# A change to a kernel

A Trainium2 kernel in raw Bass. Each change is traced through the code before it is run; then its result is given, and at the end why.

## The kernel

This version passes the check below. Parts that the changes do not touch are left out, as marked.

~~~python
import concourse.bass as bass
from concourse import mybir
from collections import namedtuple
from contextlib import ExitStack
F32 = mybir.dt.float32
F16 = mybir.dt.float16
I32 = mybir.dt.int32
U32 = mybir.dt.uint32
U16 = mybir.dt.uint16
ALU = mybir.AluOpType
ACT = mybir.ActivationFunctionType
AX = mybir.AxisListType.X
DVE = mybir.EngineType.DVE
PE = mybir.EngineType.PE
# ... lines 15 to 17 left out
P = 128
# ... lines 19 to 31 left out
GB = 4
# ... lines 33 to 79 left out
def program(nc, a, out):
    LA = Edges("by_src", 50000, 191, 2, False)
    LB = Edges("by_dst", 50000, 0, 0, False)
    LF = Edges("by_ffn_dst", 65536, 96, 1, True)
    TMAX = LF.tiles
    whole = ExitStack()
    with whole:
        scopes = [0]
        spent = []
        def scope(ctx):
            scopes[0] += 1
            n = scopes[0]
            def sb(name, shape, dt=F32):
                return ctx.enter_context(nc.sbuf_tensor(f"{name}_{n}", shape, dt))
            def pb(name, shape, dt=F32):
                return ctx.enter_context(nc.psum_tensor(f"{name}_{n}", shape, dt))
            def sem(name):
                s = nc.alloc_semaphore(f"{name}_{n}")
                ctx.callback(spent.append, s)
                return s
            return sb, pb, sem
# ... lines 101 to 104 left out
        sb, _, sem = scope(whole)
# ... lines 106 to 109 left out
        def linker(eng, sem, base=0):
# ... lines 111 to 119 left out
        X = sb("X", [P, NT + 1, D])
        ident = sb("ident", [P, P])
        iota_row = sb("iota_row", [P, P])
        before = sb("before", [P, P])
# ... lines 124 to 126 left out
        list_dram = {e.name: nc.dram_tensor(f"list_{e.name}", [e.rows, e.width], F32, kind="Internal").ap()
# ... lines 128 to 202 left out
        def rank_scope(sb, pb, sem, e, psR, psT, psn, spare=None, like=None, work=None):
# ... lines 204 to 236 left out
        def rank_tables(link, v):
# ... lines 238 to 241 left out
            link(nc.vector.tensor_tensor(v["column"][:, :, :], iota16[:, 0:NT].unsqueeze(1).to_broadcast([P, NT, NT]),
                                         iota16[:, 0:NT].unsqueeze(2).to_broadcast([P, NT, NT]), ALU.is_equal))
# ... lines 244 to 252 left out
        def rank_edges(dve, link, e, v, dst, n, payload):
# ... lines 254 to 256 left out
            for b in range(NT):
                nc.vector.tensor_scalar(v["mask"][:, b, :], v["blk"][:, :], float(b), MEMBER, ALU.is_equal, ALU.mult).then_inc(v["masked"], 1)
# ... lines 259 to 362 left out
        def join_quarters(link, e, room, bits, got, there, with_ids):
            ID, DL, WT = planes[e.name]
# ... lines 365 to 376 left out
            link(nc.vector.tensor_scalar(DL[:, T], part, 1.0, None, ALU.subtract))
# ... lines 378 to 382 left out
            link(nc.vector.tensor_tensor(WT[:, T], bits[0].bitcast(F32), there[:, :, 1], ALU.add))
# ... lines 384 to 400 left out
        def pairs_into_tiles(link, e, sel):
            for c in range(4):
                m = nc.vector.tensor_scalar(sel[:, c, :], iota16[0:QUARTER, 0:e.whole], tile_of_pair[e.name][:, c:c + 1], None, ALU.is_equal)
# ... lines 404 to 416 left out
        def unpack(link, e, room, pieces, HV, extra=None, with_ids=None):
            ID, DL, _ = planes[e.name]
# ... lines 419 to 432 left out
            link(nc.vector.tensor_scalar(DL[:, T], part, 1.0, None, ALU.subtract))
        def setup():
            with ExitStack() as ctx:
                sb, pb, sem = scope(ctx)
# ... lines 437 to 442 left out
                psV = pb("psV", [P, 4, 512])
                psX = pb("psX", [P, 2, 512])
                psN, psB = psX[:, 0, :], psX[:, 1, :]
                psS = pb("psS", [P, 512])
                psQ = pb("psQ", [P, 512])
                ranked = rank_scope(sb, pb, sem, LA, [psV[:, r, :] for r in range(4)], psN, psS)
# ... lines 449 to 495 left out
                with nc.Block(no_gpsimd_drain=True) as block:
# ... lines 497 to 534 left out
                    def _(pool):
# ... lines 536 to 555 left out
                        for e in (LA, LB, LF):
                            ID, DL, WT = planes[e.name]
                            nc.gpsimd.memset(ID[:, e.tiles:], 0.0).then_inc(own, 1)
                            nc.gpsimd.memset(DL[:, e.tiles:], -1.0).then_inc(own, 1)
# ... lines 560 to 577 left out
                    def _(dve):
# ... lines 579 to 581 left out
                        link(nc.vector.tensor_copy(iota_row[:, :], ioti[:, 0:P]))
# ... lines 583 to 615 left out
                        def place(i, r):
                            n = r * FOUR if i is None else i * (2 * FOUR) + (2 * FOUR + r * FOUR)
                            for j in range(FOUR):
                                m = nc.vector.tensor_scalar(Pp[:, r, j, :], iota16[:, 0:P], la["pos"][:, col(n + j)], None, ALU.is_equal)
                            m.then_inc(placed_p, 1)
                            for j in range(FOUR):
                                for k in range(2):
                                    nc.vector.tensor_scalar(Pk[:, r, j, k, :], iota16[:, 0:P], la["pos"][:, col(n + j)], part_f[:, col(n + j), k],
                                                            ALU.is_equal, ALU.mult)
                            for j in range(FOUR):
                                m = nc.vector.tensor_scalar(Ot[:, r, j, :], iota16[:, 0:LA.tiles], la["tile"][:, col(n + j)], None, ALU.is_equal)
# ... lines 627 to 758 left out
        def dense(name, groups, rows, ln=True, got=None, front=None, first=None, col=None, W=None, scale=None, into=None,
# ... lines 760 to 763 left out
            with ExitStack() as ctx:
                sb, pb, sem = scope(ctx)
# ... lines 766 to 770 left out
                if turns:
# ... lines 772 to 774 left out
                    psT = pb("psT", [P, RB, 512])
                if W is not None:
                    RL = 3 if first is None else 2
                    psL = pb("psL", [P, RL, 512])
                if small is not None:
                    sW, sn, sout, sbias = small
                    HALF = 13
                    psG = pb("psG", [P, 2, 512])
# ... lines 783 to 788 left out
                if first is not None:
                    ats = sb("ats", [P, 4, KD, P])
                    psA = pb("psA", [P, 2, 512])
                    psY = pb("psY", [P, 2, 512])
# ... lines 793 to 1097 left out
        def edge_sum(name, e, table, W, acc, begin, AD, c, each=None):
            with ExitStack() as ctx:
                sb, pb, sem = scope(ctx)
                ID, DL, _ = planes[e.name]
                ids = sb("ids", [P, DEEP, EG], I32)
                G = sb("G", [P, DEEP, EG, W])
                S = sb("S", [P, GB, EG, P])
                psM = pb("psM", [P, EG, 512])
                St = sb("St", [P, GB, EG, P])
                z = sb("z", [P, EG, HEADS])
                psS = pb("psS", [P, 2, 512])
                psE = pb("psE", [P, 2, 64, 2 * HEADS])
# ... lines 1110 to 1121 left out
                with nc.Block() as block:
# ... lines 1123 to 1180 left out
                    def _(pe):
                        def turn(i, k0):
                            g = k0 % GB
                            hold(pe, s_ready, k0 + 1 if i is None else i * DEEP + (k0 + 1))
                            for j in range(EG):
                                m = nc.tensor.transpose(psS[:, k0 % 2, j * P:(j + 1) * P], S[:, g, j, :], ident[:, :])
# ... lines 1187 to 1196 left out
                        for j in range(EG):
                            nc.tensor.matmul(psM[:, j, 0:W], S[:, GB - 1, j, :], G[:, DEEP - 1, j, :], start=True, stop=True).then_inc(summed, 1)
# ... lines 1199 to 1203 left out
                            fetch(None, k, bl[k * EG:(k + 1) * EG])
                        def trip(i, last=False):
                            for g in range(ENDS if last else DEEP):
                                if g % GB == 0:
                                    _, bl = nc.values_load_multi_w_load_instructions(
                                        blk[e.name][0:1, bass.ds(i * TRIP + (g * EG + 3 * EG), U)], engines=[PE], min_val=0, max_val=NT - 1,
                                        skip_runtime_bounds_check_because="the chip clamps the block to the last one")
                                turn(i, g + 2)
                                pe.wait_ge(weighed, i * DEEP + (g + 1))
                                for j in range(EG):
                                    pe.wait_ge(added, i * TRIP + (g * EG + j + 1 + EG))
                                    nc.tensor.matmul(psM[:, j, 0:W], S[:, g % GB, j, :], G[:, g, j, :], start=True, stop=True).then_inc(summed, 1)
                                fetch(i, g + 2, bl[g % GB * EG:(g % GB + 1) * EG])
                        for i in range(trips - 1):
                            trip(i)
                        trip(trips - 1, last=True)
                    @block.vector
                    def _(dve):
                        def make_s(i, k0, j):
                            t = slice(k0 * EG + j, k0 * EG + j + 1) if i is None else bass.ds(i * TRIP + (k0 * EG + j), 1)
                            m = nc.vector.tensor_scalar(S[:, k0 % GB, j, :], iota_row[:, :], DL[:, t], None, ALU.is_equal)
                            if j == EG - 1:
                                m.then_inc(s_ready, 1)
                        def add_up(i, n0, b):
                            dve.wait_ge(summed, n0 + FREE + 1 if i is None else i * TRIP + (n0 + FREE + 1))
                            dve.wait_ge(added, n0 + EG if i is None else i * TRIP + (n0 + EG))
                            ab = acc[:, bass.ds(b, 1), 0:W].rearrange("p a d -> p (a d)")
                            nc.vector.tensor_tensor(ab, ab, psM[:, n0 % EG, 0:W], ALU.add).then_inc(added, 1)
                        def score(i, k0):
                            g = k0 % DEEP
                            gas = G[:, g, :, HEADS * c:HEADS * c + HEADS]
                            dve.wait_ge(fetched, k0 + 1 if i is None else i * DEEP + (k0 + 1))
                            there = (k0 // DEEP + 1) * (16 * EG)
                            dve.wait_ge(gathered[g], there if i is None else i * (16 * EG) + there)
                            nc.vector.tensor_tensor(z[:, :, :], gas, psE[:, k0 % 2, 0:EG, 0:HEADS], ALU.add).then_inc(z_step, 1)
                            dve.wait_ge(z_step, 2 * k0 + 1 if i is None else i * (2 * DEEP) + (2 * k0 + 1))
                            nc.vector.scalar_tensor_tensor(out=z[:, :, :], in0=z[:, :, :], scalar=SLOPE, in1=z[:, :, :], op0=ALU.mult, op1=ALU.max).then_inc(z_step, 1)
                            dve.wait_ge(z_step, 2 * k0 + 2 if i is None else i * (2 * DEEP) + (2 * k0 + 2))
                            nc.vector.tensor_tensor(z[:, :, :], z[:, :, :], psE[:, k0 % 2, 0:EG, HEADS:2 * HEADS], ALU.subtract).then_inc(scored, 1)
                        nc.vector.memset(S[:, GB - 1, :, :], 0.0)
                        nc.vector.memset(G[:, DEEP - 1, :, :], 0.0).then_inc(cleared, 1)
                        for k in range(AHEAD):
                            for j in range(EG):
                                make_s(None, k, j)
                        begin().then_inc(added, EG)
                        score(None, 0)
                        def trip(i, last=False):
                            for g in range(ENDS if last else DEEP):
                                if g % GB == 0:
                                    _, bl = nc.values_load_multi_w_load_instructions(
                                        blk[e.name][0:1, bass.ds(i * TRIP + g * EG, U)], engines=[DVE], min_val=0, max_val=NT - 1,
                                        skip_runtime_bounds_check_because="the chip clamps the block to the last one")
                                    if each is not None:
                                        each(i * 2 + g // GB)
                                dve.wait_ge(powered, i * DEEP + (g + 1))
                                if not on_act:
                                    gas = G[:, g, :, HEADS * c:HEADS * c + HEADS]
                                    gh = G[:, g, :, 0:HEADS * c].rearrange("p j (h c) -> p j h c", h=HEADS)
                                    nc.vector.tensor_tensor(gh, gh, gas.unsqueeze(3).to_broadcast([P, EG, HEADS, c]), ALU.mult).then_inc(weighed, 1)
                                for j in range(EG):
                                    add_up(i, g * EG + j, bl[g % GB * EG + j])
                                if not last or g + 1 < ENDS:
                                    score(i, g + 1)
                                for j in range(EG):
                                    make_s(i, g + AHEAD, j)
                        for i in range(trips - 1):
                            trip(i)
                        trip(trips - 1, last=True)
                        _, bl = nc.values_load_multi_w_load_instructions(
                            blk[e.name][0:1, done:done + EG], engines=[DVE], min_val=0, max_val=NT - 1,
                            skip_runtime_bounds_check_because="the chip clamps the block to the last one")
                        for j in range(EG):
                            add_up(None, done + j, bl[j])
        def tile_sum(name, e, table, W, acc, begin, job=None, each=None, later=None):
            PAIRS, TILES = e.tiles // U, e.whole // EG
            RG = RING // EG
            with ExitStack() as ctx:
                sb, pb, sem = scope(ctx)
                ID, DL, WT = planes[e.name]
                ids = sb("ids", [P, GB, EG], I32)
# ... lines 1284 to 1289 stand in the diff
                if job is not None:
                    HV = -(-job.e.tiles // 512)
                    HW = job.e.tiles // HV
                    Pp = sb("Pp", [P, 2 * EG, P], F16)
                    Pk = sb("Pk", [P, 2 * EG, 2, P], F16)
                    Ot = sb("Ot", [P, 2 * EG, job.e.tiles], F16)
                    none = sb("none", [P, HW], F16)
                    psV = pb("psV", [P, 2, HV, 512])
                    extra = sb("extra", [P, job.e.tiles, 1]) if job.extra is not None else None
                    back = sem("back")
                    room = flat[:, 0:4 * job.e.tiles]
                    by_tile_too = job.e is not LF
                    if by_tile_too:
                        c0 = 4 * job.e.tiles
                        sel = flat[0:QUARTER, c0:c0 + 4 * job.e.whole].rearrange("p (c t) -> p c t", c=4)
                        c0 += 4 * job.e.whole
                        apart = flat[0:QUARTER, c0:c0 + 4 * P].rearrange("p (c n) -> p c n", c=4)
                ids_ready, s_ready = sem("ids_ready"), sem("s_ready")
                placed_p, placed_t, scaled, moved = sem("placed_p"), sem("placed_t"), sem("scaled"), sem("moved")
                sorted_all, unpacked = sem("sorted_all"), sem("unpacked")
                planed, turned_ids, ids_apart, ids_there = sem("planed"), sem("turned_ids"), sem("ids_apart"), sem("ids_there")
                gathered = [sem(f"gathered{g}") for g in range(GB)]
                summed, added, cleared, landed = sem("summed"), sem("added"), sem("cleared"), sem("landed")
                FREE = (GB - 1) * EG
                if later is not None:
                    rows_t, w_own = later
                    psO = pb("psO", [P, 512])
                    own_t = sb("own_t", [P, KD, P])
                    own_copied, own_given, own_taken = sem("own_copied"), sem("own_given"), sem("own_taken")
                with nc.Block() as block:
                    @block.sync
                    def _(sp):
                        sp.sem_inc(landed, GB)
                        if job is not None and job.extra is not None:
                            sp.dma_start(extra[:, :, :], job.extra.rearrange("(p t) r -> p t r", p=P)).then_inc(back, 16)
                            sp.wait_ge(back, 16)
                        with sp.Fori(0, TILES // GB) as i:
                            for g in range(GB):
                                sp.wait_ge(gathered[g], i * (16 * EG) + 16 * EG)
                                sp.sem_inc(landed, 1)
                        for k in range(TILES // GB * GB, TILES):
                            sp.wait_ge(gathered[k % GB], (k // GB + 1) * (16 * EG))
                            sp.sem_inc(landed, 1)
                    @block.scalar
                    def _(act):
                        def take_ids(i, k0):
                            if i is None:
                                act.wait_ge(summed, k0 * EG + EG)
                                src = tile_ids[e.name][:, k0 * EG:k0 * EG + EG]
                            else:
                                act.wait_ge(summed, i * U + (k0 * EG + EG))
                                act.wait_ge(landed, i * GB + (k0 + 1))
                                src = tile_ids[e.name][:, bass.ds(i * U + k0 * EG, EG)]
                            nc.scalar.copy(ids[:, k0 % GB, :], src).then_inc(ids_ready, 1)
                        def pieces(n, ring):
                            act.wait_ge(placed_p, n + 1)
                            for k in range(2):
                                m = nc.scalar.activation(Pk[:, ring, k, :], Pp[:, ring, :], ACT.Copy, scale=job.piece(k, n))
                            m.then_inc(scaled, 1)
                        act.wait_ge(cleared, 1)
                        for k in range(AHEAD):
                            take_ids(None, k)
                        if job is not None:
                            for j in range(EG):
                                pieces(j, j)
                        def own_tile(n):
                            nc.scalar.copy(own_t[:, :, :], (rows_t[:, n, :, :] if isinstance(n, int) else rows_t[:, n, :, :].rearrange("p t k n -> p (t k) n"))).then_inc(own_copied, 1)
                        if later is not None:
                            own_tile(0)
                        with act.Fori(0, TILES // GB) as i:
                            for g in range(GB):
                                take_ids(i, g + AHEAD)
                                if g == 1 and later is not None:
                                    act.wait_ge(own_given, i + 1)
                                    own_tile(bass.ds(i + 1, 1))
                                if job is not None:
                                    for j in range(EG):
                                        pieces(i * U + (g * EG + EG + j), (g + 1) % 2 * EG + j)
                        if later is not None:
                            for n in range(TILES // GB + 1, PAIRS):
                                act.wait_ge(own_given, n)
                                own_tile(n)
                        if job is not None:
                            with act.Fori(TILES // GB, listing) as i:
                                for g in range(GB):
                                    for j in range(EG):
                                        pieces(i * U + (g * EG + EG + j), (g + 1) % 2 * EG + j)
                    @block.gpsimd
                    def _(pool):
                        def gather(k):
                            for j in range(EG):
                                pool.indirect_dma_start(G[:, k % RG * EG + j, :], None, table,
                                                        bass.IndirectOffsetOnAxis(ids[:, k % GB, j:j + 1], 0)).then_inc(gathered[k % GB], 16)
                        with pool.Fori(0, TILES // RG) as i:
                            for k in range(RG):
                                hold(pool, ids_ready, i * RG + (k + 1))
                                gather(k)
                        for k in range(TILES // RG * RG, TILES):
                            pool.wait_ge(ids_ready, k + 1)
                            gather(k)
                    @block.tensor
                    def _(pe):
                        def carry(n, ring):
                            pe.wait_ge(placed_t, n + 1)
                            pe.wait_ge(scaled, n + 1)
                            for k in range(2):
                                for v in range(HV):
                                    m = nc.tensor.matmul(psV[:, k, v, 0:HW], Pk[:, ring, k, :], Ot[:, ring, v * HW:(v + 1) * HW],
                                                         start=False, stop=False)
                            m.then_inc(moved, 1)
                        def bracket(first):
                            for k in range(2):
                                for v in range(HV):
                                    m = nc.tensor.matmul(psV[:, k, v, 0:HW], none[:, 0:P], none[:, :], start=first, stop=not first)
                            return m
                        def products(i, g, at, due, lists):
                            pe.wait_ge(s_ready, i * GB + (g + 1))
                            pe.wait_ge(landed, due[g])
                            for j in range(EG):
                                pe.wait_ge(added, i * U + (g * EG + j + 1 + EG))
                                nc.tensor.matmul(psM[:, j, 0:W], S[:, g, j, :], G[:, bass.ds(at[g * EG + j], 1), :].rearrange("p a w -> p (a w)"),
                                                 start=True, stop=True).then_inc(summed, 1)
                                if lists:
                                    carry(i * U + (g * EG + j), g % 2 * EG + j)
                        pe.sem_inc(summed, FREE)
                        pe.wait_ge(cleared, 1)
                        if job is not None:
                            bracket(True)
                        for j in range(EG):
                            nc.tensor.matmul(psM[:, j, 0:W], S[:, GB - 1, j, :], G[:, (GB - 1) * EG + j, :], start=True, stop=True).then_inc(summed, 1)
                        def trip(i, lists):
                            _, at = nc.values_load_multi_w_load_instructions(
                                slot[e.name][0:1, bass.ds(i * U, U)], engines=[PE], min_val=0, max_val=RING - 1,
                                skip_runtime_bounds_check_because="a tile's number modulo the ring")
                            _, due = nc.values_load_multi_w_load_instructions(
                                groups_due[e.name][0:1, bass.ds(i * GB, GB)], engines=[PE], min_val=GB + 1, max_val=GB + TILES,
                                skip_runtime_bounds_check_because="at least one group, at most all of them")
                            if later is not None:
                                pe.wait_ge(own_copied, i + 1)
                                pe.wait_ge(own_taken, i + 1)
                                for k in range(KD):
                                    m = nc.tensor.matmul(psO[:, 0:D], own_t[:, k, :], w_own[:, k, :],
                                                         start=(k == 0), stop=(k == KD - 1))
                                m.then_inc(own_given, 1)
                            for g in range(GB):
                                products(i, g, at, due, lists)
                        lists = PAIRS if job is None else listing
                        for i in range(lists):
                            trip(i, job is not None)
                        for i in range(lists, PAIRS):
                            trip(i, False)
                        if job is not None:
                            bracket(False).then_inc(sorted_all, 1)
                            if by_tile_too:
                                pe.wait_ge(planed, 1)
                                turn_ids(job.e, psM[:, 0, :]).then_inc(turned_ids, 1)
                                pe.wait_ge(ids_apart, 1)
# ... lines 1447 to 1458 stand in the diff
                            nc.vector.tensor_scalar(Pp[:, ring, :], iota16[:, 0:P], job.pos(n), None, ALU.is_equal).then_inc(placed_p, 1)
                            nc.vector.tensor_scalar(Ot[:, ring, :], iota16[:, 0:job.e.tiles], job.tile(n), None, ALU.is_equal).then_inc(placed_t, 1)
                        def add_up(i, n0, b):
                            dve.wait_ge(summed, n0 + FREE + 1 if i is None else i * U + (n0 + FREE + 1))
                            dve.wait_ge(added, n0 + EG if i is None else i * U + (n0 + EG))
                            ab = acc[:, bass.ds(b, 1), 0:W].rearrange("p a d -> p (a d)")
                            nc.vector.tensor_tensor(ab, ab, psM[:, n0 % EG, 0:W], ALU.add).then_inc(added, 1)
                        if job is not None:
                            nc.vector.memset(none[:, :], 0.0)
                        nc.vector.memset(S[:, GB - 1, :, :], 0.0)
                        nc.vector.memset(G[:, (GB - 1) * EG:GB * EG, :], 0.0).then_inc(cleared, 1)
                        for k in range(AHEAD):
                            for j in range(EG):
                                make_s(None, k, j)
                        begun = begin()
                        if begun is None:
                            dve.sem_inc(added, EG)
                        else:
                            begun.then_inc(added, EG)
                        if job is not None:
                            for j in range(EG):
                                place(j, j)
                            dve.sem_inc(moved, EG)
                        if later is not None:
                            dve.sem_inc(own_taken, 1)
                        def trip(i, lists):
                            _, bl = nc.values_load_multi_w_load_instructions(
                                blk[e.name][0:1, bass.ds(i * U, U)], engines=[DVE], min_val=0, max_val=NT - 1,
                                skip_runtime_bounds_check_because="the chip clamps the block to the last one")
                            if each is not None and later is None:
                                each(i)
                            for g in range(GB):
                                if g == 2 and later is not None:
                                    dve.wait_ge(own_given, i + 1)
                                    each(i, psO[:, 0:D]).then_inc(own_taken, 1)
                                for j in range(EG):
                                    add_up(i, g * EG + j, bl[g * EG + j])
                                    make_s(i, g + AHEAD, j)
                                    if lists:
                                        dve.wait_ge(moved, i * U + (g * EG + j + 1))
                                        place(i * U + (g * EG + EG + j), (g + 1) % 2 * EG + j)
                        lists = PAIRS if job is None else listing
                        for i in range(lists):
                            trip(i, job is not None)
                        for i in range(lists, PAIRS):
                            trip(i, False)
                        _, bl = nc.values_load_multi_w_load_instructions(
                            blk[e.name][0:1, e.tiles:e.tiles + EG], engines=[DVE], min_val=0, max_val=NT - 1,
                            skip_runtime_bounds_check_because="the chip clamps the block to the last one")
                        for j in range(EG):
                            add_up(None, e.tiles + j, bl[j])
                        if job is not None:
                            link = linker(dve, unpacked)
                            dve.wait_ge(sorted_all, 1)
                            dve.wait_ge(summed, e.tiles + FREE + EG)
                            if extra is not None:
                                dve.wait_ge(back, 16)
                            def ids_first():
                                dve.sem_inc(planed, 1)
                                pairs_into_tiles(link, job.e, sel)
                                dve.wait_ge(turned_ids, 1)
                                link(nc.vector.tensor_copy(apart, psM[0:QUARTER, 0, :].rearrange("p (c n) -> p c n", c=4)))
                                dve.sem_inc(ids_apart, 1)
                            unpack(link, job.e, room, [psV[:, k, :, 0:HW] for k in range(2)], HV, None if extra is None else extra[:, :, 0],
                                   ids_first if by_tile_too else None)
                            if by_tile_too:
                                dve.wait_ge(ids_there, 1)
                                link(nc.vector.tensor_copy(tile_ids[job.e.name][:, 0:job.e.whole], psM[:, 1, 0:job.e.whole]))
        def route(E, early=None, keep_rows=False):
            with ExitStack() as ctx:
                sb, pb, sem = scope(ctx)
                M8 = sb("M8", [P, NT, 8])
                I8 = sb("I8", [P, NT, 8], U32)
                If = sb("If", [P, NT, 8])
                dd = sb("dd", [P, NT, 1])
                ee = sb("ee", [P, NT, 1])
                sel = sb("sel", [P, 2, NT, 8])
                mask = sb("mask", [P, NT, 8])
                tot = sb("tot", [P, 8, NT])
                incl = sb("incl", [P, 8, NT])
# ... lines 1539 to 1558 left out
                psD = pb("psD", [P, 512])
# ... lines 1560 to 1562 left out
                psP = pb("psP", [P, 512])
                psC = pb("psC", [P, 512])
                best, found, chain, dready, eready = sem("best"), sem("found"), sem("chain"), sem("dready"), sem("eready")
                masked, counted = sem("masked"), sem("counted")
                with nc.Block(no_gpsimd_drain=True) as block:
                    @block.vector
                    def _(dve):
# ... lines 1570 to 1580 left out
                        io = iota_row[:, 0:8].unsqueeze(1).to_broadcast([P, NT, 8])
                        def bc(v):
                            return v.to_broadcast([P, NT, 8])
                        link(nc.vector.tensor_tensor(sel[:, 0, :, :], io, bc(If[:, :, 0:1]), ALU.is_equal))
                        link(nc.vector.tensor_tensor(sel[:, 1, :, :], io, bc(If[:, :, 1:2]), ALU.is_equal))
# ... lines 1586 to 1628 left out
                        for c in range(2):
                            nc.vector.tensor_tensor(in_tile[:, c, :, :], iota16[:, 0:NS].unsqueeze(1).to_broadcast([P, NT, NS]),
                                                    tile16[:, c, :].unsqueeze(2).to_broadcast([P, NT, NS]), ALU.is_equal).then_inc(tiled, 1)
# ... lines 1632 to 1636 left out
                        for c in range(2):
                            for t in range(0, NT, PB):
                                nc.vector.tensor_tensor(in_pos[:, c, t:t + PB, :], iota16[:, 0:P].unsqueeze(1).to_broadcast([P, PB, P]),
                                                        pos16[:, c, t:t + PB].unsqueeze(2).to_broadcast([P, PB, P]), ALU.is_equal).then_inc(placed, 1)
                        both = ends[0:1, :, :].rearrange("p c e -> p (c e)")
                        if tiles.spread:
                            by_quad = past[:, :, :].rearrange("p (q s) e -> p q s e", s=4)
                            link(nc.vector.tensor_tensor(by_quad[:, :, 0:3, :], iota_row[0:1, 0:2 * FULL:2].rearrange("p (q s) -> p q s", s=3).unsqueeze(3).to_broadcast([1, E, 3, 16]),
                                                         both.unsqueeze(1).unsqueeze(1).to_broadcast([1, E, 3, 16]), ALU.is_ge))
                            link(nc.vector.tensor_tensor(by_quad[:, :, 3, :], iota_row[0:1, 2 * FULL:NS].unsqueeze(2).to_broadcast([1, E, 16]),
                                                         both.unsqueeze(1).to_broadcast([1, E, 16]), ALU.is_ge))
                        else:
                            link(nc.vector.tensor_tensor(past[:, 0:FULL, :], iota_row[0:1, 0:2 * FULL:2].unsqueeze(2).to_broadcast([1, FULL, 16]),
                                                         both.unsqueeze(1).to_broadcast([1, FULL, 16]), ALU.is_ge))
                            link(nc.vector.tensor_tensor(past[:, FULL:FULL + E, :], iota_row[0:1, 2 * FULL:NS].unsqueeze(2).to_broadcast([1, E, 16]),
# ... lines 1652 to 1661 left out
                        link(nc.vector.tensor_scalar(none[:, :], dest[:, :], 0.0, None, ALU.is_equal))
# ... lines 1663 to 1690 left out
        def experts(name, E, Hd, func, w1, b1, w2, b2, sorts=False, resid=False):
# ... lines 1692 to 1696 left out
            with ExitStack() as ctx:
                sb, pb, sem = scope(ctx)
# ... lines 1699 to 1727 left out
                psT = pb("psT", [P, 2, KD, TT])
                psH = pb("psH", [P, 2, 512])
                psY = pb("psY", [P, 2 * HALVES, 512])
# ... lines 1731 to 1981 left out
        with ExitStack() as ctx:
            sb, pb, sem = scope(ctx)
            acc = XN
            tile_sum("spmm", LA, tab1[0], W1TAB, acc, lambda: None, job=Job(LB, 0))
# ... lines 1986 to 1991 left out
        with ExitStack() as ctx:
            sb, pb, sem = scope(ctx)
# ... lines 1994 to 2038 left out
        with ExitStack() as ctx:
            sb, pb, sem = scope(ctx)
# ... lines 2041 to 2046 left out
            tile_sum("gcn", LA, tabx, D, XN, lambda: None,
                     job=Job(LF, LF.by_pool, list_dram[LF.name][0:LF.slots, :]), each=lambda i: add_to(tile_of(X, i), row["gcn2"][:, :]))
# ... lines 2049 to 2088 left out
        with ExitStack() as ctx:
            sb, pb, sem = scope(ctx)
# ... lines 2091 to 2143 left out
~~~

## The check

Each version is built for the chip and then run in the instruction-level simulator with its race detector on. The run must end, and the outputs must be finite and agree with the reference within bounds. A version can fail by a data race, a semaphore race, a deadlock, NaN or inf, wrong values, a read of memory that it has not written, or a refusal by the build. The simulator fills memory that was never written with NaN and refuses most reads of bytes that still belong to an earlier tile.

## Change 1, to the kernel above

~~~diff
--- before.py
+++ after.py
@@ -1284,6 +1284,8 @@
                 G = sb("G", [P, RING, W])
                 S = sb("S", [P, GB, EG, P])
                 psM = pb("psM", [P, EG, 512])
+                places = iota_row[:, :] if job is not None else psM[:, 0, 512 - P:512]
+                numbered = sem("numbered")
                 flat = G[:, :, :].rearrange("p s w -> p (s w)")
                 columns = 0 if job is None else job.e.cols - job.first
                 listing = -(-columns // U)
@@ -1447,12 +1449,15 @@
                                 ids_by_tile(job.e, apart, sel, psM[:, 1, :]).then_inc(ids_there, 1)
                     @block.vector
                     def _(dve):
+                        if job is None:
+                            nc.vector.tensor_copy(places, iota_row[:, :]).then_inc(numbered, 1)
+                            dve.wait_ge(numbered, 1)
                         def make_s(i, k0, j):
                             t = slice(k0 * EG + j, k0 * EG + j + 1) if i is None else bass.ds(i * U + (k0 * EG + j), 1)
                             if WT is None:
-                                m = nc.vector.tensor_scalar(S[:, k0 % GB, j, :], iota_row[:, :], DL[:, t], None, ALU.is_equal)
+                                m = nc.vector.tensor_scalar(S[:, k0 % GB, j, :], places, DL[:, t], None, ALU.is_equal)
                             else:
-                                m = nc.vector.tensor_scalar(S[:, k0 % GB, j, :], iota_row[:, :], DL[:, t], WT[:, t], ALU.is_equal, ALU.mult)
+                                m = nc.vector.tensor_scalar(S[:, k0 % GB, j, :], places, DL[:, t], WT[:, t], ALU.is_equal, ALU.mult)
                             if j == EG - 1:
                                 m.then_inc(s_ready, 1)
                         def place(n, ring):
~~~

### Trace

1. The hunks, in order.
 - Hunk 1, in `tile_sum`: adds `places`, which is `iota_row[:, :]` with a job and `psM[:, 0, 512 - P:512]` without one, so columns 384..511 of PSUM bank j=0 of `psM`. It also allocates semaphore `numbered`.
 - Hunk 2, in the vector block: when `job is None`, a `tensor_copy` of `iota_row` into `places`, then a wait on `numbered`. `make_s` reads `places` in place of `iota_row`.

2. Which calls take the new path? The printed calls `spmm` and `gcn` both pass `job=`, so `places` is `iota_row` there and nothing changes. The code keeps branches for `job is None` (`lists = PAIRS if job is None else listing`) and a `later` argument that no printed call uses. Lines 1994 to 2038, 2049 to 2088 and 2091 to 2143 are left out; a call without a job probably stands there, as LF's planes are filled by gcn's job. The rest traces that path.

3. Do the matmul writes overlap `places`? `nc.tensor.matmul(psM[:, j, 0:W], ...)` writes columns 0..W-1 of bank j. Overlap in bytes needs W above 384. W is D or W1TAB; G is `[P, RING, W]` in fp32. D is KD*P wide at most (`own_t` is `[P, KD, P]`, and `psO[:, 0:D]` fits 512). The value of D is not printed. In any case the bank is shared: bank 0 holds both the j=0 product and `places`.

4. Does start=True damage the data outside its columns? The Trainium skill's PSUM page states that first_mm clears only bits over the bank, and bytes not written keep their data. So values at 384..511 survive if W is at most 384.

5. Who orders PE writes to bank 0 against DVE reads of bank 0 by `make_s`? In the passing code, PE's matmul j=0 waits `added >= i*U + g*EG + j + 1 + EG`, so it follows the add_up that read the bank, and DVE's add_up waits `summed`. `make_s` had no PSUM operand, hence for bank 0 no wait tied to PE was needed.

6. Run the prologue. DVE copies `places`, waits numbered >= 1, memsets S and G with `cleared` +1, then runs `make_s(None, k, j)` for AHEAD*EG columns, reading bank 0. PE: `pe.sem_inc(summed, FREE)`, `pe.wait_ge(cleared, 1)`, then at once `nc.tensor.matmul(psM[:, j, 0:W], S[:, GB - 1, j, :], ...)` for j=0, writing bank 0. After `cleared` nothing holds PE back: no `s_ready` or `added` wait precedes these matmuls. DVE's prologue make_s reads of bank 0 therefore run while PE writes bank 0, on all 128 partitions.

7. Could the copy itself race? Its completion precedes the memset that raises `cleared`, because of `dve.wait_ge(numbered, 1)`. PE's first write comes after it. Closed. The initial read of `iota_row` is from setup, an earlier block. Legality also closes: fp32 PSUM write, and one PSUM tensor input with an SBUF pointer scalar DL[:, t] and WT.

8. Middle trip, i=1, g=0, j=0: DVE does add_up(n0=0), which raises `added` to U+EG+1, then `make_s(1, AHEAD, 0)` reads bank 0. PE's `products` at g=0, j=0 waits `added >= U + 1 + EG`, met exactly by that add_up. So the matmul of tile U into bank 0 is released at the moment DVE starts the `make_s` reading bank 0. The other waits, `s_ready >= GB+1` and `landed`, are satisfied by earlier make_s groups if AHEAD is at least 1. The matmul into bank 0 and the DVE read overlap. The same holds for j=1 and later: make_s for j=1 reads bank 0 while the matmul of j=0 may still stand in flight. This recurs on every trip.

9. Is this a fault when the columns are disjoint? The PSUM page says any pairing of two engines on one bank × 32-partition quadrant raises PSUM_COLLISION, disjoint columns included, with readers mostly getting wrong data. No quadrant separation exists here, since both use all 128 partitions. No semaphore orders the pair, so it is a bank conflict. If W exceeded 384 the bytes would overlap as well, again an unordered pair.

10. Other places: PSUM size is unchanged, since `places` is a slice. Is `numbered` a deadlock or semaphore-race risk? One increment, one wait, same engine: no. When allocated with a job it stays unused. No NaN: all 128 columns are written before the reads.

11. Weighing: with a job nothing changes; without one, the first matmuls after `cleared` and the prologue `make_s` reads share bank 0 unordered. Whether a jobless call exists lies in left-out lines, but a `later` path without a job (`lists = PAIRS if job is None`) makes it likely. The forecast is a PSUM bank conflict reported by the race detector before any value is compared.

Verdict before the run: it fails with a data race (chance of passing: 6 in 100).

### Result

The version failed with a data race.

~~~text
PsumBankConflict: PSUM bank conflict (core 0): PE WRITE(psM_29) and the earlier DVE READ(psM_29) both use PSUM bank 0, partitions 0-31, and nothing orders them: the earlier instruction is DVE instruction #9996 and engine PE is only synchronized with DVE instructions through #9984.
Prior Instruction I-85140 : DVE TensorScalarPtr out=[dt.float32@S_29_set+1408:[[2048, 128], [1, 128]]] in=[dt.float32@psM_29_set+384:[[2048, 128], [1, 128]], dt.float32@dl_by_dst_1_set+11:[[428, 128], [1, 1]]] op0=AluOpType.is_equal reverse0=False op1=AluOpType.bypass reverse1=False apply_transpose=False is_tensor_scalar_addr=False is_scalar_tensor_tensor=False is_tensor_tensor_scan=False negate_second_output=False  update:S[s_ready_29]++1
Current Instruction I-80387 :  PE Matmult wait:S[cleared_29]>=1 out=[dt.float32@psM_29_set:[[2048, 128], [1, 257]]] in=[dt.float32@G_29_set+3084:[[12336, 128], [1, 257]], dt.float32@S_29_set+1536:[[2048, 128], [1, 128]]] start_tensor_calc=True stop_tensor_calc=True tile_size=(128, 128) tile_position=(0, 0)  update:S[summed_29]++1
~~~

## Trying a fix

Step 6 found this fault. DVE #9996 is the last prologue `make_s`, reading `psM_29` at column 384; PE's first matmul waits only `cleared_29`, which covers DVE through #9984, and writes bank 0. `places` needs a bank that PE never writes.

~~~diff
--- before.py
+++ after.py
@@ -1285,5 +1285,5 @@
                 S = sb("S", [P, GB, EG, P])
                 psM = pb("psM", [P, EG, 512])
-                places = iota_row[:, :] if job is not None else psM[:, 0, 512 - P:512]
+                places = iota_row[:, :] if job is not None else pb("psI", [P, 512])[:, 0:P]
                 numbered = sem("numbered")
                 flat = G[:, :, :].rearrange("p s w -> p (s w)")
~~~

A full-bank tensor leaves `places` to DVE alone, so neither the prologue nor any trip shares a bank with a matmul. The row length 2048 of `psM_29` gives four banks; `psI` makes five, and `psO` with `later` six of eight. The tensor is not allocated beside `psV`. The remaining risk is PSUM held by a left-out enclosing scope, which appears small. The copy is still finished before the reads through `numbered`. Chance of passing: 92 in 100.

The patched version passed the check.

The pass confirms that a bank of its own for `places` clears the reported conflict and fits in PSUM at each call built, which settles the forecast's guess about a left-out enclosing scope; the patched version was not run on a chip. The patch cures the fault and adds no wait. It gives up the reuse of spare `psM` columns, at the cost of one more bank in calls without a job. No printed line shows another place to mend.

## Why change 1 failed

The deciding rule is in the message and on the Trainium skill's PSUM page: two engines on one bank and quadrant must be ordered, even at disjoint columns. In the passing kernel `make_s` took `iota_row` from SBUF, so releasing PE at `cleared` was harmless. That page measures such overlaps on trn2 as PSUM_COLLISION with mostly wrong reads, so a chip is exposed too. This kernel on a chip: not run.

The trace in hindsight. The forecast of the trace was right, and step 6 decided it. Step 8 errs in "`s_ready >= GB+1` and `landed`, are satisfied by earlier make_s groups": `make_s` raises `s_ready` alone, while `landed` is raised by `sp.sem_inc(landed, 1)` after `gathered`. The conflict it describes in later trips is likely but not reported; the patched version moves `places` out of that bank there too. Steps 2 and 11 guessed at a call without a job; the result proves one, on `dl_by_dst`. The doubt in steps 3 and 9 about W above 384 is settled for this call: W is 257, so the bytes are disjoint and only the bank is shared.

To carry over. When an operand moves from SBUF into spare columns of a PSUM tile that TensorE writes, find the waits that order each new VectorE read against every matmul into the same bank and 32-partition quadrant, starting with the first matmuls after the clearing step; disjoint columns are no protection.
